# A change to a kernel

A Trainium2 kernel in raw Bass. Each change is traced through the code before it is run; then its result is given, and at the end why.

## The inputs

From the reference program:

~~~python
kernel_name = 'mk_macaron_d1_jaxref_r4_a535d3'
~~~

The reference program's inputs, by name, type and shape:

~~~text
L0_attn_x: float32 [1, 4096, 256]
L0_attn_WQ: float32 [16, 16, 256]
L0_attn_WK: float32 [16, 16, 256]
L0_attn_WV: float32 [16, 16, 256]
L0_attn_WO: float32 [16, 256, 16]
L0_ffn_W_exp: float32 [256, 1024]
L0_ffn_b_exp: float32 [1024]
L0_ffn_up_weights: float32 [10, 512, 2, 2]
L0_ffn_up_bias: float32 [1024]
L0_ffn_down_weights: float32 [10, 512, 2, 2]
L0_ffn_W_con: float32 [1024, 256]
L0_ffn_b_con: float32 [256]
L0_ffn_down_bias: float32 [256]
~~~

## The kernel

This version passes the check below. Parts that the changes do not touch are left out, as marked.

~~~python
import concourse.bass as bass
from concourse import mybir
from contextlib import ExitStack
f32 = mybir.dt.float32
f32r = mybir.dt.float32r
i32 = mybir.dt.int32
bf16 = mybir.dt.bfloat16
ALU = mybir.AluOpType
ACT = mybir.ActivationFunctionType
AX = mybir.AxisListType
S, D, H, DH = 4096, 256, 16, 16
HID, STAGES = 1024, 10
P = 128
TILE = 512
NT = S // TILE
NB = S // P
BT = TILE // P
DK = D // P
HB = HID // P
INNER = 7
DV = DH + 1
PARTS = 2
# ... lines 23 to 25 left out
SC = GROUPS * DH
# ... lines 27 to 29 left out
ORDER = [5, 4, 3, 2, 1, 0, 6, 7]
# ... lines 31 to 33 left out
LAST = {j: max(n for n, (a, _) in enumerate(CH) if a == j) for j in range(NT)}
# ... lines 35 to 37 left out
NU = len(UNITS)
UNIT_N = H * NU
GROUP = 3
GROUP_N = UNIT_N // GROUP + 1
VALUES_BEHIND = 3
FINAL_BEHIND = 3
S_BANKS = 3
P_BUFFERS = 8
C_BUFFERS = 6
FOLD_WIDTHS = (256,)
# ... lines 48 to 53 stand in the diff
H_AHEAD = 7
MX0_FIRST = (BT - 1) * BT
LAST_LEFT = len(MX0[NT - 2]) - 4
SLICE = 2 * 16
# ... lines 58 to 65 left out
def place(j):
    return (j + 2) % NT
W_LEN = w_offset(INNER)
MU_ORDER = (0, 2, 1, 3)
# ... lines 70 to 76 stand in the diff
        X = sb("X", [P, NB, D])
        OA = sb("OA", [P, NB, D])
        V = sb("V", [P, NB, H, DV])
        KT = sb("KT", [P, S])
        QT = sb("QT", [P, S])
        PG = sb("PG", [P, HB, TILE])
        PB = [PG[:, i, :] for i in range(P_BUFFERS)]
        VH = sb("VH", [P, NB, DV])
        MU, MUL = sb("MU", [P, DK, HID]), sb("MUL", [P, DK, HID])
        MD = sb("MD", [P, HB, D])
        WQ, WK, WO = (sb(n, [P, DK, D]) for n in ("WQ", "WK", "WO"))
        XN = sb("XN", [P, BT, D])
        XTH, XTL = (sb(n, [P, DK, TILE]) for n in ("XTH", "XTL"))
        X2 = sb("X2", [P, PARTS, DK, TILE])
        X2H, X2L = X2[:, 0, :, :], X2[:, 1, :, :]
        W2 = sb("W2", [P, PARTS, 3, DK, D])
        WH, WL = W2[:, 0, :, :, :], W2[:, 1, :, :, :]
        G = PG
        SP3 = [OA[:, 16 + 4 * i:20 + 4 * i, :].rearrange("p a b -> p (a b)")
               .rearrange("p (k t) -> p k t", k=PARTS) for i in range(4)]
        XN2A = OA[:, 0:BT, :]
        OS3 = sb("OS3", [P, O_BUFFERS, P])
        OS = [OS3[:, i, :] for i in range(O_BUFFERS)]
        MASK = sb("MASK", [P, TILE + 3 * P], bf16)
# ... lines 101 to 107 left out
        OB = sb("OB", [P, D])
        OB2 = OS3[:, 0:D // P, :].rearrange("p a b -> p (a b)")
        BNS = sb("BNS", [P, NB, 6])
        LN = sb("LN", [P, 4, NB])
        MEAN = sb("MEAN", [P, NB])
        RSTD = sb("RSTD", [P, NB])
        MXP = sb("MXP", [P, NB, NT])
        NEGM = sb("NEGM", [P, NB // 2])
        MP = sb("MP", [P, 2, PARTS, NB // 2])
        MT = [sb(f"MT{i}", [P, Q32]) for i in range(2)]
        PS = ctx.enter_context(nc.psum_tensor("PS", [P, 8 * 512], f32))
# ... lines 119 to 122 left out
        def y_bank(b, y=None):
            return bank((4 if y == Y_W0 else 6) + b % 2, D)
# ... lines 125 to 127 left out
            TURNS += h[:H_AHEAD] + ([("qk", (t - 1) * 4 + w) for w in range(4)] if t else []) + h[H_AHEAD:]
        def turn_bank(kind, i):
            return 2 + TURNS.index((kind, i)) % 2
        def before_in_bank(kind, i):
# ... lines 132 to 139 stand in the diff
        g_ = G[:, :, :].rearrange("p a b -> p (a b)")
        def wide(i):
# ... lines 142 to 147 stand in the diff
        FOLD_A = 2 * HB * (D + 1)
        FU, FD = fold_scratch(oa), fold_scratch(vv)
        V_TAIL = NB * H * DV - DK * D
        WV = vv[:, V_TAIL:V_TAIL + DK * D].rearrange("p (k d) -> p k d", k=DK)
        BW = D + 1
        WE = g_[:, 0:HB * BW].rearrange("p (b d) -> p b d", b=HB)
        WC = MD
# ... lines 155 to 157 left out
        AT = oa[:, FOLD_A:FOLD_A + HID]
        def wc_block(b):
            return WC[:, b, :]
        o_parts = nc.dram_tensor("o_parts", [H, Q32, S], f32).ap()
        scratch = {n: nc.dram_tensor(f"{n}_parts", [PARTS, H * DH, S], f32).ap() for n in "qk"}
        const_rdy, dve_seq, pool_seq = sem("const_rdy"), sem("dve_seq"), sem("pool_seq")
        in_up, in_down = ([sem(f"{n}{s}") for s in range(INNER)] for n in ("in_up", "in_down"))
        in_we, in_wc, in_d, in_proj, in_bias = (
            sem(n) for n in ("in_we", "in_wc", "in_d", "in_proj", "in_bias"))
        x_in = [sem(f"x_in{t}") for t in range(NT)]
        a_up, a_down = sem("a_up"), sem("a_down")
        fold_ps, mix_a, mix_v, mu_ps, mu_ev, mu_low, xt_high = (
            sem(n) for n in ("fold_ps", "mix_a", "mix_v", "mu_ps", "mu_ev", "mu_low", "xt_high"))
        at_ps, at_ev, md_ps, md_ev, gb_rdy, ob_rdy = (
            sem(n) for n in ("at_ps", "at_ev", "md_ps", "md_ev", "gb_rdy", "ob_rdy"))
        bns_done, ln_step, var_rdy, std_rdy = sem("bns_done"), sem("ln_step"), sem("var_rdy"), sem("std_rdy")
        xn_rdy, tr_ps, xt_rdy, xb_rdy = sem("xn_rdy"), sem("tr_ps"), sem("xt_rdy"), sem("xb_rdy")
        ot_rdy, x2_half = sem("ot_rdy"), sem("x2_half")
        w_high, w_low, x2_high, x2_rdy = sem("w_high"), sem("w_low"), sem("x2_high"), sem("x2_rdy")
        os_out = [sem(f"os_out{i}") for i in range(O_BUFFERS)]
        ld_o = [sem(f"ld_o{i}") for i in range(2)]
        h_ps, gelu_done, y_ps, y_ev = sem("h_ps"), sem("gelu_done"), sem("y_ps"), sem("y_ev")
        qk_ps, hi_done, parts_done = (
            sem(n) for n in ("qk_ps", "hi_done", "parts_done"))
        parts_out = [sem(f"parts_out{i}") for i in range(4)]
        v_ps, v_ev = sem("v_ps"), sem("v_ev")
        att_init = sem("att_init")
        ld_ck, ld_cq, ld_nk, ld_nq = ([sem(f"ld_{n}{t}") for t in range(NT)] for n in ("ck", "cq", "nk", "nq"))
        m_ld = [sem("m_ld0"), sem("m_ld1")]
        m_ld_n = [sem("m_ld_n0"), sem("m_ld_n1")]
        st_ps, exp_done, masked, pv_done = sem("st_ps"), sem("exp_done"), sem("masked"), sem("pv_done")
        mx_copied, fold_step, mx_folded = sem("mx_copied"), sem("fold_step"), sem("mx_folded")
        vh_rdy = [sem(f"vh_rdy{t}") for t in range(NT)]
# ... lines 191 to 196 stand in the diff
            return 2 * t - 1 if t else 0
        def seq_p(t):
            return 2 * t + 2 if t < NT - 1 else 2 * NT - 1
        def seq_f2(k):
# ... lines 201 to 208 left out
        def mx0_beside(t):
            late = [(t - 2, i) for i in range(MX0_FIRST, len(MX0[t - 2]))] if t >= 2 else []
            soon = [(t - 1, i) for i in range(min(MX0_FIRST, len(MX0[t - 1])))] if 1 <= t < NT else []
            if t == NT - 1:
                soon = soon[:LAST_LEFT]
            if t == NT:
                late = [(NT - 2, i) for i in range(LAST_LEFT, len(MX0[NT - 2]))]
            return [late[i:i + 2] for i in range(0, len(late), 2)], soon
        def pair(late, place):
            k = ("h5", "qk", "h7", "v").index(place)
            return late[k] if k < len(late) else []
        def beside_y(late, soon, t, b):
            left = [item for p in late[3 if t == NT - 1 else 4:] for item in p] if t < NT else []
            return (left[BT:] + soon)[BT * (b - 1):BT * b] if b else left[0:BT]
        x_v = x.rearrange("(t b p) d -> t p b d", p=P, b=BT)
        def tile_blocks(t):
            return slice(t * BT, (t + 1) * BT)
        def block_at(t, b):
            return slice(t * BT + b, t * BT + b + 1)
# ... lines 228 to 241 left out
        def mix_steps(down):
            order = (9, 8, 7) if down else (7, 8, 9)
            wt = DD if down else DU
            for k, s in enumerate(order):
# ... lines 246 to 251 left out
        def mix_src(down, k, b):
            if k == 0:
                return wc_block(b) if down else bank(b, BW)
            w = D if down else BW
            return (T0, T1)[k % 2][:, b, 0:w]
        def mix_dst(down, k, b):
            w = D if down else BW
            return (T1, T0)[k % 2][:, b, 0:w]
        O_SUM = bank(O_BANK, P)
# ... lines 261 to 270 left out
        VALUES_IN, first = [], 0
        for g in range(GROUP_N):
            last = min(GROUP * (g + 1) - VALUES_BEHIND, UNIT_N) if g < GROUP_N - 1 else UNIT_N
            stop = next((u + 1 for u in range(first, last) if ends_tile(u)), last)
            VALUES_IN.append(range(first, stop))
            first = stop
        def tile_ended(n):
            h, n = divmod(n, NCH)
            return [(h, j) for j in range(NT) if 0 <= h < H and LAST[j] == n]
# ... lines 280 to 288 left out
        COPY_N = {u: n for n, u in enumerate(u for u in range(MX_UNITS) if copied(u))}
# ... lines 290 to 294 left out
        def split_items(i):
            h, grp = divmod(i, 2)
            first, last = (LAST[ORDER[FIRST_ROWS - 1]] + 1) * BT if grp else 0, NU if grp else (
                LAST[ORDER[FIRST_ROWS - 1]] + 1) * BT
            return [h * NU + m - MX_AHEAD for m in range(first, last) if h * NU + m >= MX_AHEAD]
        def split_group(i):
            return split_items(i)[-1] // GROUP + 1
        def splits_in(g):
            return [(i, k) for i in range(1, 2 * H) for k in range(4) if split_group(i) + k // GROUP == g]
# ... lines 304 to 319 left out
        def _(sp):
# ... lines 321 to 332 left out
            for b, d in ((b_con, OB[:, :]), (down_b, OB2)):
                sp.dma_start(d, b.rearrange("(o d) -> o d", o=1).to_broadcast([P, D])).then_inc(in_bias, 16)
            for d, w in ((WQ, wq), (WK, wk), (WV, wv), (WO, wo)):
                sp.dma_start(d[:, :, :], w.rearrange("(k p) n -> p k n", p=P)).then_inc(in_proj, 16)
            def load_k(kt, h, c, sig):
                ts, hs = slice(c * TILE, (c + 1) * TILE), slice(h * DH, (h + 1) * DH)
                sp.dma_start(kt[0:2 * DH, ts], scratch["k"][0:2, hs, ts]).then_inc(sig, 16)
                sp.dma_start(kt[2 * DH:3 * DH, ts], scratch["k"][0:1, hs, ts]).then_inc(sig, 16)
            def load_q(qt, h, j, sig):
                ts, hs = slice(j * TILE, (j + 1) * TILE), slice(h * DH, (h + 1) * DH)
                to = slice(place(j) * TILE, (place(j) + 1) * TILE)
                sp.dma_start(qt[0:2 * DH, to], scratch["q"][0:1, hs, ts].to_broadcast([2, DH, TILE])).then_inc(sig, 16)
                sp.dma_start(qt[2 * DH:3 * DH, to], scratch["q"][1:2, hs, ts]).then_inc(sig, 16)
            def load_m(i):
                g = i % 2
                sp.wait_ge(mt_ev, i + 1)
                half = NB // 2
                c0 = (1 - g) * (S // 2)
                for to, sig in ((CQ, m_ld[g]), (NQ, m_ld_n[g])) if i >= 2 * (H - 1) else ((CQ, m_ld[g]),):
# ... lines 352 to 354 left out
            def store_sums(h, j):
                q = h * NT + RANK[j]
                sp.wait_ge(os_ev, q + 1)
                sp.dma_start(o_parts[h, :, j * TILE:(j + 1) * TILE].rearrange("v (b t) -> b v t", b=BT),
                             OS[q % O_BUFFERS][:, :]).then_inc(os_out[q % O_BUFFERS], 16)
            def load_sums(k):
                j = tile_at(k)
                q = (H - 1) * NT + k
# ... lines 363 to 365 left out
                ts = slice(j * TILE, (j + 1) * TILE)
                for i in range(DK):
                    hs = slice(i * P // DH, (i + 1) * P // DH)
                    sp.dma_start(OT[k % 2][:, i, :], o_parts[hs, 0:DH, ts]).then_inc(ld_o[k % 2], 16)
                    sp.dma_start(SUMS[k % 2][:, i, :], o_parts[hs, DH:DV, ts].to_broadcast([P // DH, DH, TILE])
                                 ).then_inc(ld_o[k % 2], 16)
            def store_part(t, w):
                part = PART_AT[w]
                sp.wait_ge(parts_done, t * 4 + w + 1 + FREE_QK)
                dst = scratch["q" if part < 2 else "k"][:, (part % 2) * P:(part % 2 + 1) * P, t * TILE:(t + 1) * TILE]
# ... lines 376 to 395 left out
            for s in range(-AHEAD, H * NCH + 3):
                for i in range(1, 2 * H):
# ... lines 398 to 400 left out
                j, c = CH[n] if h < H - 1 else (0, 1)
# ... lines 402 to 409 left out
                j, c = CH[n] if 0 <= h < H - 1 else (0, 1)
# ... lines 411 to 419 left out
                for h, j in tile_ended(s - 3):
                    if h == H - 1 and RANK[j] < 2:
# ... lines 422 to 430 left out
            for g in range(2):
                sp.wait_ge(m_ld[g], 16 * BT * H)
                sp.wait_ge(m_ld_n[g], 16 * BT)
        @block.gpsimd
        def _(pool):
# ... lines 436 to 444 left out
            nc.gpsimd.affine_select(out=MASK[:, :], in_=MASK[:, :], compare_op=ALU.is_ge, fill=-1e30, base=3 * P,
                                    pattern=[[-1, TILE + 3 * P]], channel_multiplier=1).then_inc(const_rdy, 1)
# ... lines 447 to 452 left out
            inner_product(nc.gpsimd, FD, link, in_down)
            pool.sem_inc(a_down, 1)
            def add_bias(t, n):
                pool.wait_ge(xn_rdy, n + 1)
# ... lines 457 to 464 stand in the diff
                    pool.sem_inc(passed[0], 1)
                nc.gpsimd.tensor_copy(VH[:, c * BT:(c + 1) * BT, :],
                                      V[:, c * BT:(c + 1) * BT, h, :]).then_inc(vh_rdy[c], 1)
# ... lines 468 to 475 left out
            def fold(u):
# ... lines 477 to 480 left out
                for k, w in enumerate(FOLD_WIDTHS):
                    done = steps + 3 * k
                    d = c[:, w:2 * w]
                    nc.gpsimd.tensor_tensor(d, d, c[:, 0:w], ALU.subtract).then_inc(fold_step, 1)
# ... lines 485 to 487 left out
                    last = nc.gpsimd.tensor_tensor(c[:, 0:w], d, c[:, 0:w], ALU.add)
                    if w != FOLD_WIDTHS[-1]:
                        last.then_inc(fold_step, 1)
                        pool.wait_ge(fold_step, done + 3)
                last.then_inc(mx_folded, 1)
            def copies_v_in(g):
                for u in group_units(g - 2) if g >= 2 else ():
                    h, _, j, c, k = unit(u)
                    if j == NT - 1 and k == BT - 1 and h < H - 1:
# ... lines 497 to 503 stand in the diff
                for u in items_in(g):
                    if copied(u):
                        fold(u)
                copies_v_in(g)
            def low_hidden(k):
                for b in range(HB):
                    pool.wait_ge(gelu_done, (k + NT) * HB + b + 1 + FREE_H)
                    nc.gpsimd.tensor_tensor(GL[:, b, :].bitcast(f32r), G[:, b, :], GH[:, b, :], ALU.subtract
                                            ).then_inc(gl_rdy, 1)
# ... lines 513 to 516 left out
        def _(act):
            act.sem_inc(gelu_done, FREE_H)
# ... lines 519 to 524 left out
            def std(k, cols):
                act.wait_ge(var_rdy, k + 1)
                nc.scalar.activation(LN[:, 3, cols], LN[:, 2, cols], ACT.Sqrt).then_inc(std_rdy, 1)
            def mix_a_side(down, stages, blocks=range(HB)):
                for k, b, ia, ib, wa, wb in mix_steps(down):
# ... lines 530 to 535 left out
                    nc.scalar.activation(TT[:, b, 0:D if down else BW], mix_src(down, k, ia), ACT.Copy,
                                         scale=wa).then_inc(mix_a, 1)
            std(0, slice(0, 2 * BT))
            act.wait_ge(in_d, 16)
            mix_a_side(0, (0, 1, 2))
            for n, i in enumerate(MU_ORDER):
# ... lines 542 to 547 stand in the diff
                    act.wait_ge(h_ps, n * HB + b + 1)
                    src = bank(turn_bank("h", n * HB + b) if isinstance(n, int) and n < NT else 2 + b % 4)
                    if n >= NT:
# ... lines 551 to 556 stand in the diff
                for i in range(2):
                    act.wait_ge(at_ps, i + 1)
                    nc.scalar.activation(AT[:, i * 512:(i + 1) * 512], bank(6 + i), ACT.Copy).then_inc(at_ev, 1)
                for i in range(4):
                    act.wait_ge(md_ps, i + 1)
                    nc.scalar.activation(MD[:, 2 * i:2 * i + 2, :].rearrange("p a b -> p (a b)"), bank(5 + i % 3), ACT.Copy,
                                         scale=0.5).then_inc(md_ev, 1)
            def high_weights():
                act.wait_ge(in_proj, 64)
                for i, w in enumerate((WQ, WK, WV)):
                    nc.scalar.activation(WH[:, i, :, :].bitcast(f32r), w[:, :, :], ACT.Copy
                                         ).then_inc(w_high, 1)
            def high_parts(t):
                for w in range(4):
                    act.wait_ge(parts_out[w], t * 16 + 16)
                    act.wait_ge(qk_ps, t * 4 + w + 1)
                    nc.scalar.activation(SP3[w][:, 0, :].bitcast(f32r), bank(turn_bank("qk", t * 4 + w)), ACT.Copy).then_inc(hi_done, 1)
            def take_v(t, blocks=range(BT)):
                for b in blocks:
                    act.wait_ge(v_ps, t * BT + b + 1)
                    nc.scalar.activation(V[:, t * BT + b, :, 0:DH],
                                         y_bank(b).rearrange("p (h v) -> p h v", v=DH), ACT.Copy
                                         ).then_inc(v_ev, 1)
# ... lines 580 to 585 stand in the diff
                    nc.scalar.activation(EXP_FIRST[:, :], ident[:, 0:1], ACT.Exp)
                    act.wait_ge(tr_ps, seq_p(t - 1) + 1)
                    nc.scalar.activation(X2H[:, 1, :].bitcast(f32r), bank(1), ACT.Copy).then_inc(x2_half, 1)
                if t == 0:
# ... lines 590 to 595 left out
                    gelus(0, 0, range(6, H_AHEAD))
                elif t < NT:
                    gelus(t, t, range(H_AHEAD))
                if t:
# ... lines 600 to 610 stand in the diff
                _, _, j, c, k = unit(u)
                q0 = P * k if j == c else 0
                if u >= P_BUFFERS:
                    act.wait_ge(pv_done, u - P_BUFFERS + 1)
                act.wait_ge(st_ps, u + 1)
                nc.scalar.activation(PB[u % P_BUFFERS][:, q0:TILE], bank(s_bank(u))[:, q0:TILE],
                                     ACT.Exp, scale=1.0 / DH ** 0.5).then_inc(exp_done, 1)
            def copy_maxima(u):
# ... lines 619 to 625 left out
                nc.scalar.activation(COPY[n % C_BUFFERS], bank(mx_bank(u)), ACT.Copy).then_inc(mx_copied, 1)
            def take_sums(u):
# ... lines 628 to 632 left out
                nc.scalar.activation(OS[q % O_BUFFERS][:, :], O_SUM, ACT.Copy).then_inc(os_ev, 1)
            for g in range(GROUP_N):
# ... lines 635 to 637 left out
                    if copied(u):
                        copy_maxima(u)
                for u in VALUES_IN[g]:
                    if ends_tile(u):
# ... lines 642 to 651 stand in the diff
            seq = [0]
            def link(ins):
                seq[0] += 1
                ins.then_inc(dve_seq, 1)
# ... lines 656 to 671 left out
            def finish_stats(k, cols, w, done, before_std=None, here=False):
# ... lines 673 to 675 left out
                L = [LN[:, i, 0:w] for i in range(4)]
                me, mo = BNS[:, cols, 1], BNS[:, cols, 4]
                ve, vo = BNS[:, cols, 2], BNS[:, cols, 5]
                dve.wait_ge(bns_done, done)
                nc.vector.tensor_tensor(L[0], me, mo, ALU.add)
                step(nc.vector.tensor_tensor(L[1], me, mo, ALU.subtract), 1)
                nc.vector.tensor_scalar(MEAN[:, cols], L[0], 0.5, None, ALU.mult)
                step(nc.vector.tensor_tensor(L[2], L[1], L[1], ALU.mult), 2)
                step(nc.vector.tensor_tensor(L[0], ve, vo, ALU.add), 3)
                step(nc.vector.tensor_scalar(L[1], L[0], 1.0 / D, EPS, ALU.mult, ALU.add), 4)
# ... lines 686 to 688 left out
                if here:
                    dve.wait_ge(var_rdy, k + 1)
                    r, v = RSTD[:, cols], L[2]
                    link(nc.vector.tensor_scalar(r.bitcast(i32), v.bitcast(i32), 1, None, ALU.logical_shift_right))
                    link(nc.vector.tensor_scalar(r.bitcast(i32), r.bitcast(i32), -1, RSQRT_BITS, ALU.mult, ALU.add))
                    for n in range(3):
                        link(nc.vector.tensor_tensor(L[0], r, r, ALU.mult))
                        link(nc.vector.scalar_tensor_tensor(L[1], L[0], -0.5, v, ALU.mult, ALU.mult))
                        last = nc.vector.scalar_tensor_tensor(r, L[1], 1.5, r, ALU.add, ALU.mult)
                        if n < 2:
                            link(last)
                    step(last, 5)
# ... lines 701 to 703 left out
                step(nc.vector.reciprocal(RSTD[:, cols], L[3]), 5)
            def normalize(dst, t, before):
                if before is not None:
                    dve.wait_ge(tr_ps, before)
                for b in range(BT):
                    last = nc.vector.tensor_scalar(
                        dst[:, b, :], X[:, block_at(t, b), :].rearrange("p o d -> p (o d)"),
                        MEAN[:, block_at(t, b)], RSTD[:, block_at(t, b)], ALU.subtract, ALU.mult)
                last.then_inc(xn_rdy, 1)
            def mix_v_side(down, stages, blocks=range(HB)):
                for i, (k, b, ia, ib, wa, wb) in enumerate(mix_steps(down)):
# ... lines 715 to 719 left out
                    nc.vector.scalar_tensor_tensor(mix_dst(down, k, b), mix_src(down, k, ib), wb,
                                                   TT[:, b, 0:D if down else BW], ALU.mult, ALU.add
                                                   ).then_inc(mix_v, 1)
            def scale_down():
                for k, b, ia, ib, wa, wb in mix_steps(1):
                    if k == 0:
                        nc.vector.tensor_scalar(TT[:, b, 0:D], mix_src(1, 0, ia), wa, None, ALU.mult).then_inc(mix_a, 1)
            def take_transposed_parts(t, seq):
                dve.wait_ge(tr_ps, seq + 1)
                b = tr_bank(seq) * 512
                src = PS[:, b:b + DK * 512].rearrange("p (k t) -> p k t", k=DK)
                nc.vector.tensor_copy(XTH[:, :, :].bitcast(f32r), src).then_inc(xt_high, 1)
                dve.wait_ge(xt_high, t + 1)
                nc.vector.tensor_tensor(XTL[:, :, :].bitcast(f32r), src, XTH[:, :, :], ALU.subtract
                                        ).then_inc(xt_rdy, 1)
            finish_stats(0, slice(0, 2 * BT), 2 * BT, 2 * BT)
# ... lines 736 to 739 left out
            def projected_parts(t):
                dve.wait_ge(tr_ps, seq_p(t) + 1)
                src = PS[:, 0:DK * 512].rearrange("p (k t) -> p k t", k=DK)
                nc.vector.tensor_copy(X2H[:, :, :].bitcast(f32r), src).then_inc(x2_high, 1)
                dve.wait_ge(x2_high, t + 1)
                nc.vector.tensor_tensor(X2L[:, :, :].bitcast(f32r), src, X2H[:, :, :], ALU.subtract
                                        ).then_inc(xt_rdy, 1)
            def projected_parts_last(t):
# ... lines 748 to 750 left out
                nc.vector.tensor_tensor(X2L[:, 0, :].bitcast(f32r), bank(0), X2H[:, 0, :], ALU.subtract
                                        ).then_inc(x2_rdy, 1)
                dve.wait_ge(x2_half, 1)
                nc.vector.tensor_tensor(X2L[:, 1, :].bitcast(f32r), bank(1), X2H[:, 1, :], ALU.subtract
                                        ).then_inc(xt_rdy, 1)
            def low_projections():
                for i, w in enumerate((WQ, WK, WV)):
                    dve.wait_ge(w_high, i + 1)
                    nc.vector.tensor_tensor(WL[:, i, :, :].bitcast(f32r), w[:, :, :], WH[:, i, :, :], ALU.subtract
                                            ).then_inc(w_low, 1)
            def low_weights():
                for n, i in enumerate(MU_ORDER):
                    cols = slice((i % 2) * 512, (i % 2 + 1) * 512)
                    dve.wait_ge(mu_ev, n + 1)
                    nc.vector.tensor_tensor(MUL[:, i // 2, cols].bitcast(f32r), bank(2 + n), MU[:, i // 2, cols],
                                            ALU.subtract).then_inc(mu_low, 1)
            def split_step(g, grp, k):
                i = 2 * g + grp
                nb = NB // 2
# ... lines 770 to 776 left out
                else:
# ... lines 778 to 780 left out
                    elif k == 2:
                        ins = nc.vector.tensor_tensor(mp[1].bitcast(f32r), r, mp[0], ALU.subtract)
# ... lines 783 to 785 left out
            def residual_block(t, y, b, beside=()):
                for item in beside:
                    maximum0(*item)
                dve.wait_ge(y_ps, y * BT + b + 2)
                xb = X[:, block_at(t, b), :].rearrange("p o d -> p (o d)")
                nc.vector.tensor_tensor(xb, y_bank(b, y), xb, ALU.add).then_inc(y_ev, 1)
# ... lines 792 to 795 left out
            def low_parts(t, beside):
                for w in range(4):
                    u = t * 4 + w
                    dve.wait_ge(hi_done, u + 1)
                    nc.vector.tensor_tensor(SP3[w][:, 1, :].bitcast(f32r), bank(turn_bank("qk", u)), SP3[w][:, 0, :],
                                            ALU.subtract).then_inc(parts_done, 1)
                    if w == 1:
                        for item in beside:
                            maximum0(*item)
            def maximum0(j, i):
                n, qs = MX0[j][i]
                maximum(MX0_START[j] + i, n, qs)
            def maximum(seq, n, qs, b=None):
                j, c = CH[n]
                b = 4 + qs % 2 if b is None else b
# ... lines 811 to 821 left out
            for t in range(NT + 1):
                late, soon = mx0_beside(t)
                if t == 0:
                    low_weights()
                    dve.wait_ge(mix_v, 3 * HB)
                    nc.vector.tensor_tensor(GB[:, :], T1[:, :, D], UB, ALU.add).then_inc(gb_rdy, 1)
# ... lines 828 to 834 left out
                else:
                    finish_stats(t + 1, slice((t - 1) * BT, t * BT), BT, NB + t * BT,
                                 here=t < NT)
                    normalize(XN2A, t - 1, seq_p(t - 2) + 1 if t > 1 else None)
                    for item in beside[2:]:
                        maximum0(*item)
# ... lines 841 to 844 left out
                for item in pair(late, "h5") if t < NT else late[0] + late[1]:
                    maximum0(*item)
# ... lines 847 to 853 left out
                if t:
                    low_parts(t - 1, pair(late, "qk") if t < NT else ())
                if t < NT:
                    for item in pair(late, "h7"):
                        maximum0(*item)
# ... lines 859 to 863 left out
                if t < NT:
                    for item in pair(late, "v") if t != NT - 1 else ():
                        maximum0(*item)
                    dve.wait_ge(xb_rdy, t + 1)
                    for b in range(BT):
                        beside = beside_y(late, soon, t, b)
                        residual_block(t, t, b, beside[:2] if b == BT - 1 else beside)
                        if t:
                            dve.wait_ge(y_ev, t * BT + b + 1 + FREE_Y)
                            stats(t, b)
                        if t == 0 and b == 1:
                            finish_stats(1, slice(2 * BT, NB), NB - 2 * BT, NB)
# ... lines 876 to 884 stand in the diff
                _, n, j, c, qs = unit(max_item(u))
                dve.wait_ge(mx_folded, COPY_N[u] + 1)
                nc.vector.tensor_reduce(MXP[:, BT * place(j) + qs, c:c + 1], COPY[COPY_N[u] % C_BUFFERS][:, 0:FOLD_WIDTHS[-1]],
                                        AX.X, ALU.max).then_inc(mx_red, 1)
# ... lines 889 to 898 left out
            def scaled(k):
                dve.wait_ge(ld_o[k % 2], 16 * 2 * DK * (k // 2 + 1))
# ... lines 901 to 903 left out
            def projected(k, y):
                t = tile_at(k)
                for b in range(BT):
                    residual_block(t, y, b)
                residual_stats(t, y)
                finish_stats(k + NT + 2, tile_blocks(t), BT, 2 * NB + k * BT + BT, here=k == 0)
# ... lines 910 to 918 stand in the diff
                scaled(k + 1)
                projected(k + 1, y_w(k + 1))
                normalize(XN, tile_at(k + 1), seq_f2(k) + 1)
                dve.wait_ge(xb_rdy, k + NT + 1)
# ... lines 923 to 930 left out
        def _(pe):
            mm = nc.tensor.matmul
            pe.sem_inc(y_ps, 1)
# ... lines 934 to 936 left out
            for b in range(HB):
                mm(bank(b, BW), AU[:, b * P:(b + 1) * P], WE[:, b, :], start=True, stop=True).then_inc(fold_ps, 1)
            pe.wait_ge(mix_v, HB)
            def transposes(src, src_rdy, n, seq):
# ... lines 941 to 943 left out
                for k in range(DK):
                    for b in range(BT):
                        last = nc.tensor.transpose(bank(tr_bank(seq) + k)[:, b * P:(b + 1) * P],
                                                   src[:, b, k * P:(k + 1) * P], ident[:, :])
                last.then_inc(tr_ps, 1)
            def turn_free(kind, i):
                before = before_in_bank(kind, i)
                if before and before[0] == "h":
                    pe.wait_ge(gelu_done, before[1] + 1 + FREE_H)
                elif before:
                    pe.wait_ge(parts_done, before[1] + 1 + FREE_QK)
            def fold_down():
                pe.wait_ge(a_down, 1)
                for i in range(2):
                    for k in range(4):
                        b = 4 * i + k
                        last = nc.tensor.transpose(PS[:, (6 + i) * 512 + k * P:(6 + i) * 512 + (k + 1) * P],
                                                   AD[:, b * P:(b + 1) * P], ident[:, :])
                    last.then_inc(at_ps, 1)
                pe.wait_ge(at_ev, 2)
                pe.wait_ge(mix_v, 6 * HB)
                for i in range(4):
                    if i == 3:
                        pe.wait_ge(md_ev, 1)
                    for k in range(2):
                        b = 2 * i + k
                        last = mm(bank(5 + i % 3)[:, k * D:(k + 1) * D], AT[:, b * P:(b + 1) * P],
                                  T1[:, b, 0:D], start=True, stop=True)
                    last.then_inc(md_ps, 1)
            def up_block(b, dst, beside=()):
                for k in range(DK):
                    for w, x in ((MU, XTH), (MU, XTL), (MUL, XTH)):
                        last = mm(dst, w[:, k, b * P:(b + 1) * P].bitcast(f32r), x[:, k, :].bitcast(f32r),
                                  start=(k == 0 and x is XTH and w is MU), stop=(k == DK - 1 and w is MUL))
                    if k < DK - 1:
                        for item in beside:
                            maximum0(*item)
                last.then_inc(h_ps, 1)
            def v_blocks(t, behind_v, beside=()):
                pe.wait_ge(xt_rdy, seq_p(t) + 1)
                for b in range(BT):
                    if b == 2:
                        for item in beside:
                            maximum0(*item)
# ... lines 988 to 993 left out
                    cols = slice(b * P, (b + 1) * P)
                    for k in range(DK):
                        high, low = WH[:, 2, k, :], WL[:, 2, k, :]
                        for i, (x, wt) in enumerate(((X2H, high), (X2H, low), (X2L, high))):
                            last = mm(y_bank(b), x[:, k, cols].bitcast(f32r), wt.bitcast(f32r),
                                      start=(k == 0 and i == 0), stop=(k == DK - 1 and i == 2))
                    last.then_inc(v_ps, 1)
            def y_block(b, lhs, rhs, nk, beside=(), y=None):
                for k in range(nk):
                    last = mm(y_bank(b, y), lhs[:, k, b * P:(b + 1) * P], rhs[:, k, :],
                              start=(k == 0), stop=(k == nk - 1))
                    if k % 4 == 3:
# ... lines 1006 to 1011 stand in the diff
                    for loaded in (ld_nk[j], ld_nq[j], ld_ck[j], ld_cq[j]):
                        pe.wait_ge(loaded, SLICE)
                pe.wait_ge(mx_red, seq + 1)
                n, qs = MX0[j][i]
                maximum(seq, n, qs, 4 + qs % 2, QT[:, :], KT[:, :], P)
            def maximum(seq, n, qs, b, q=NQ, k=NK, rows=SC):
                j, c = CH[n]
                w = (qs + 1) * P if j == c else TILE
                mm(bank(b, w), q[0:rows, (BT * place(j) + qs) * P:(BT * place(j) + qs + 1) * P].bitcast(f32r),
                   k[0:rows, c * TILE:c * TILE + w].bitcast(f32r), start=True, stop=True).then_inc(mx_ps, 1)
# ... lines 1022 to 1032 left out
            for n, i in enumerate(MU_ORDER):
                pe.wait_ge(mix_v, 2 * HB + 4 * (i % 2) + 4)
                for k in range(4):
                    last = nc.tensor.transpose(bank(2 + n)[:, k * P:(k + 1) * P],
                                               T1[:, (i % 2) * 4 + k, (i // 2) * P:(i // 2 + 1) * P], ident[:, :])
                last.then_inc(mu_ps, 1)
            for t in range(NT + 1):
                late, soon = mx0_beside(t)
                if t < NT:
                    pe.wait_ge(xt_rdy, seq_f(t) + 1)
                    for b in range(H_AHEAD):
# ... lines 1044 to 1048 left out
                        up_block(b, bank(turn_bank("h", t * HB + b)), pair(late, "h5") if b == H_AHEAD - 1 else ())
                else:
                    transposes(XN2A, xn_rdy, seq_p(t - 1), seq_p(t - 1))
                    for item in late[0] + late[1]:
                        maximum0(*item)
                if t:
                    if t == 1:
                        pe.wait_ge(w_low, 3)
# ... lines 1057 to 1061 left out
                    for w in range(4):
# ... lines 1063 to 1065 left out
                        cols = slice((part % 2) * P, (part % 2 + 1) * P)
                        for k in range(DK):
                            if t == NT and w == 0 and k:
                                pe.wait_ge(xt_rdy, seq_p(t - 1) + 1)
                            high, low = WH[:, part // 2, k, cols], WL[:, part // 2, k, cols]
                            for i, (wt, x) in enumerate(((high, X2H), (high, X2L), (low, X2H))):
                                last = mm(bank(turn_bank("qk", u)), wt.bitcast(f32r), x[:, k, :].bitcast(f32r),
                                          start=(k == 0 and i == 0), stop=(k == DK - 1 and i == 2))
                        last.then_inc(qk_ps, 1)
                        if t < NT and w == 1:
                            for item in pair(late, "qk"):
                                maximum0(*item)
                if t < NT:
                    for b in range(H_AHEAD, HB):
                        turn_free("h", t * HB + b)
                        up_block(b, bank(turn_bank("h", t * HB + b)), pair(late, "h7") if b == HB - 1 else ())
# ... lines 1082 to 1085 left out
                if t and t != NT - 1:
                    v_blocks(t - 1, t == NT, pair(late, "v") if t < NT else ())
                if t < NT:
                    pe.wait_ge(gelu_done, t * HB + HB + FREE_H)
                    if t == 0:
                        pe.wait_ge(md_ev, 4)
                    for b in range(BT):
                        if b < 2 and 0 < t < NT - 1:
                            pe.wait_ge(v_ev, (t - 1) * BT + b + 3 + FREE_V)
                        elif b < 2 and t == NT - 1:
                            pe.wait_ge(v_ev, (t - 1) * BT + FREE_V)
# ... lines 1097 to 1103 stand in the diff
            pe.wait_ge(att_init, 1)
            pe.wait_ge(const_rdy, 2)
            def scores(u):
                h, n, j, c, k = unit(u)
# ... lines 1108 to 1120 left out
                if u == MX_UNITS + S_BANKS:
                    pe.wait_ge(mx_red, H * NMX + FREE_MX)
# ... lines 1123 to 1128 left out
                mm(bank(s_bank(u))[:, q0:TILE], kt[0:SM, kb * P:(kb + 1) * P].bitcast(f32r),
                   qt[0:SM, place(j) * TILE + q0:(place(j) + 1) * TILE].bitcast(f32r),
                   start=True, stop=True).then_inc(st_ps, 1)
            def values(u):
# ... lines 1133 to 1141 left out
                for qs in range(kb if j == c else 0, BT):
                    last = mm(O_SUM[qs * Q32:qs * Q32 + DV, :], VH[:, c * BT + kb, :],
                              PB[u % P_BUFFERS][:, qs * P:(qs + 1) * P],
                              start=(j == c and kb == 0), stop=(c == 0 and kb == (qs if j == c else BT - 1)))
                last.then_inc(pv_done, 1)
            def y_blocks(y, blocks, lhs, rhs, nk):
                for b in blocks:
                    pe.wait_ge(y_ev, y * BT + b + 1)
                    y_block(b, lhs, rhs, nk, y=y)
# ... lines 1151 to 1159 left out
            for g in range(GROUP_N):
# ... lines 1161 to 1167 left out
                last_head = g - (H - 1) * NU // GROUP
                for b in range(BT):
                    if last_head == WO_AT[b]:
                        if b == 0:
                            pe.wait_ge(mx_red, H * NMX + FREE_MX)
                            pe.wait_ge(ot_rdy, 1)
                        y_blocks(Y_W0, (b,), XT2B, WO, DK)
                if last_head == XT_AT:
                    transposes(XN, xn_rdy, 2 * NT, seq_f2(0))
# ... lines 1177 to 1190 stand in the diff
                    pe.wait_ge(gelu_done, (k + NT) * HB + b + 1)
                    up_block(b, bank(2 + b % 4))
            pe.wait_ge(exp_done, UNIT_N)
            pe.wait_ge(os_ev, H * NT)
            for k in range(NT - 1):
                up2(k)
# ... lines 1197 to 1203 stand in the diff
            up2(NT - 1)
            y2_blocks(NT - 1, Y_LAST, range(BT))
def kernel(L0_attn_x, L0_attn_WQ, L0_attn_WK, L0_attn_WV, L0_attn_WO, L0_ffn_W_exp, L0_ffn_b_exp,
           L0_ffn_up_weights, L0_ffn_up_bias, L0_ffn_down_weights, L0_ffn_W_con, L0_ffn_b_con, L0_ffn_down_bias):
# ... lines 1208 to 1218 left out
    def heads_last(w):
        return np.asarray(w).transpose(2, 0, 1).reshape(D, H * DH)
    arrays = {
        "x": np.asarray(L0_attn_x).reshape(S, D),
# ... lines 1223 to 1233 left out
        "wo": np.asarray(L0_attn_WO).transpose(0, 2, 1).reshape(H * DH, D),
# ... lines 1235 to 1238 left out
    out = nc.dram_tensor("out", (S, D), f32, kind="ExternalOutput").ap()
    program(nc, *ins, out)
    r = run_bass_kernel_spmd(nc, [arrays], core_ids=[0])
    return r.results[0]["out"].reshape(1, S, D)
~~~

## The check

Each version is built for the chip and then run in the instruction-level simulator with its race detector on. The run must end, and the outputs must be finite and agree with the reference within bounds. A version can fail by a data race, a semaphore race, a deadlock, NaN or inf, wrong values, a read of memory that it has not written, or a refusal by the build. The simulator fills memory that was never written with NaN and refuses most reads of bytes that still belong to an earlier tile. The race detector takes semaphore waits and drains, with what follows from them, as order. Queue order serves between TensorE's matmuls and transposes, except in the row-tile case below; on another engine it does not order a compute instruction's write after an earlier compute instruction's read, whatever the distance. It also counts as data races, when nothing orders them, two engines on one PSUM bank and 32-partition quadrant, reads included; two matmuls from different row tiles of one tiling mode into one bank and quadrant; and two Pool instructions in which different Q7 cores both read or both write the same 16 partitions, the cores being counted from each operand's start partition. A wait on an engine's compute instruction covers its earlier compute instructions. Most reads of SBUF or PSUM bytes last written under another tensor's name are refused, padding included.

## Change 1, to the kernel above

~~~diff
--- before.py
+++ after.py
@@ -48,6 +48,7 @@
 FOLD_STEPS = 3 * len(FOLD_WIDTHS) - 1
 K_FIRST = {c: min(n for n, (_, a) in enumerate(CH) if a == c) for c in range(NT)}
 FIRST_ROWS = 4
+FIRST_V = NB - 2 * BT
 MX0 = [[(CH.index((j, c)), qs) for c in range(j, -1, -1) for qs in range(BT) if CH.index((j, c)) < AHEAD]
        for j in range(NT)]
 MX0_START = [sum(len(m) for m in MX0[:j]) for j in range(NT)]
@@ -70,7 +71,9 @@
 def program(nc, x, w_exp_t, up_w, outer, down_w, w_con, b_con, down_b, wq, wk, wv, wo, out):
     ctx = ExitStack()
     with ctx:
+        AT_BYTE = {}
         def sb(name, shape, dt=f32):
+            AT_BYTE[name] = nc.sbuf_base
             return ctx.enter_context(nc.sbuf_tensor(name, shape, dt))
         def sem(name):
             return ctx.enter_context(nc.semaphore(name))
@@ -132,8 +135,7 @@
             n = TURNS.index((kind, i))
             return TURNS[n - 2] if n >= 2 else None
         GH, GL = (t[:, :].rearrange("p (b t) -> p b t", b=HB) for t in (KT, QT))
-        MDH = W2[:, :, :, :, :].rearrange("p a w k d -> p (a w k d)")[:, 0:HB * D].rearrange("p (b d) -> p b d", b=HB)
-        MDL = X2[:, :, :, :].rearrange("p a k t -> p (a k t)").rearrange("p (b d) -> p b d", b=HB)
+        KEPT = W2[:, :, :, :, :].rearrange("p a w k d -> p (a w k d)")[:, 0:HB // 2 * D]
         CK, CQ, NK, NQ = KT[0:NEXT, :], QT[0:NEXT, :], KT[NEXT:P, :], QT[NEXT:P, :]
         oa = OA[:, :, :].rearrange("p a b -> p (a b)")
         vv = V[:, :, :, :].rearrange("p a b c -> p (a b c)")
@@ -142,6 +144,23 @@
             return oa[:, i * DK * TILE:(i + 1) * DK * TILE].rearrange("p (k t) -> p k t", k=DK)
         COPY = [oa[:, 5 * DK * TILE + i * TILE:5 * DK * TILE + (i + 1) * TILE] for i in range(C_BUFFERS)]
         OT, SUMS, XT2B = [wide(i) for i in range(2)], [wide(2 + i) for i in range(2)], wide(4)
+        def rounded_at(name, home, first, n):
+            return nc.alloc_sbuf_tensor_at(name, [P, n], f32, offset=AT_BYTE[home] + 4 * first)
+        GH0_OA = rounded_at("GH0_OA", "OA", BT * D, (HB - 2) * TILE)
+        GH0_V = rounded_at("GH0_V", "V", FIRST_V * H * DV, 2 * TILE)
+        MDH_V = rounded_at("MDH_V", "V", FIRST_V * H * DV + 2 * TILE, HB // 2 * D)
+        MDH_Q, MDH_K = (rounded_at(f"MDH_{w}", w, 0, DK * D) for w in ("WQ", "WK"))
+        MDL_ALL = rounded_at("MDL", "MD", 0, HB * D)
+        GL0_ALL = rounded_at("GL0", "PG", 0, HB * TILE)
+        def pieces(t, w, n):
+            return [t[:, i * w:(i + 1) * w] for i in range(n)]
+        GH0, GL0 = pieces(GH0_OA, TILE, HB - 2) + pieces(GH0_V, TILE, 2), pieces(GL0_ALL, TILE, HB)
+        MDH_HOMES = [MDH_Q[:, :], MDH_K[:, :]] + pieces(MDH_V, DK * D, 2)
+        MDH0 = [b for t in MDH_HOMES for b in pieces(t, D, 2)]
+        MDH = MDH0[0:HB // 2] + pieces(KEPT, D, HB // 2)
+        MDL = pieces(MDL_ALL, D, HB)
+        GH2, GL2 = ([t[:, b, :] for b in range(HB)] for t in (GH, GL))
+        XTH_ALL = XTH[:, :, :].rearrange("p k t -> p (k t)")
         def fold_scratch(t):
             w, a = t[:, 0:W_LEN], FOLD_A
             return dict(w=w, a=[t[:, a:a + HID], t[:, a + HID:a + 2 * HID]])
@@ -191,6 +210,7 @@
         mx_ps, mx_red, m_step, mt_ev = (sem(n) for n in ("mx_ps", "mx_red", "m_step", "mt_ev"))
         os_ev, out_done = sem("os_ev"), sem("out_done")
         mdh_rdy, mdl_rdy, gl_rdy = sem("mdh_rdy"), sem("mdl_rdy"), sem("gl_rdy")
+        gh_rdy, mdh_kept, mdh_back, ones_rdy = (sem(n) for n in ("gh_rdy", "mdh_kept", "mdh_back", "ones_rdy"))
         passed = [sem(f"passed_{e}") for e in ("pool", "dve", "pe", "sp")]
         FREE_Y, FREE_H, FREE_QK, FREE_V, FREE_MX = 2, 4, 4, 2, 2
         def seq_f(t):
@@ -457,8 +477,23 @@
                 nc.gpsimd.tensor_tensor(X[:, tile_blocks(t), :], X[:, tile_blocks(t), :],
                                         OB[:, :].unsqueeze(1).to_broadcast([P, BT, D]), ALU.add).then_inc(xb_rdy, 1)
             pool.wait_ge(ob_rdy, 1)
+            def low_second():
+                pool.wait_ge(mdh_rdy, len(MDH_HOMES))
+                pool.wait_ge(y_ps, BT + 1)
+                for i, high in enumerate(MDH_HOMES):
+                    nc.gpsimd.tensor_tensor(MDL_ALL[:, i * DK * D:(i + 1) * DK * D].bitcast(f32r),
+                                            MD[:, 2 * i:2 * i + 2, :].rearrange("p a b -> p (a b)"), high, ALU.subtract).then_inc(mdl_rdy, 1)
+            def low_gelu(t):
+                for b in range(HB):
+                    pool.wait_ge(gh_rdy, (t - 1) * HB + b + 1)
+                    nc.gpsimd.tensor_tensor(GL0[b].bitcast(f32r), G[:, b, :], GH0[b], ALU.subtract).then_inc(gl_rdy, 1)
             for t in range(NT):
                 add_bias(t, seq_f(t))
+                if t == 1:
+                    low_second()
+                if t:
+                    low_gelu(t)
+            nc.gpsimd.tensor_copy(XTH_ALL.bitcast(f32r), MDH_V[:, :]).then_inc(mdh_kept, 1)
             def copy_v(h, c):
                 if h:
                     pool.wait_ge(pv_done, (h - 1) * NU + (CH.index((NT - 1, c)) + 1) * BT)
@@ -497,7 +532,11 @@
                         copy_v(h + 1, c)
             pool.wait_ge(v_ev, NT * BT + FREE_V)
             for c in ORDER:
+                if c == FIRST_V // BT:
+                    pool.wait_ge(ones_rdy, 1)
                 copy_v(0, c)
+            pool.wait_ge(mdh_kept, 1)
+            nc.gpsimd.tensor_copy(KEPT.bitcast(f32r), XTH_ALL).then_inc(mdh_back, 1)
             for g in range(GROUP_N):
                 for u in group_units(g):
                     mask(u)
@@ -542,6 +581,15 @@
                 act.wait_ge(mu_ps, n + 1)
                 nc.scalar.activation(MU[:, i // 2, (i % 2) * 512:(i % 2 + 1) * 512].bitcast(f32r), bank(2 + n), ACT.Copy
                                      ).then_inc(mu_ev, 1)
+            def high_gelu(t, b):
+                act.wait_ge(gelu_done, t * HB + b + 1 + FREE_H)
+                nc.scalar.activation(GH0[b].bitcast(f32r), G[:, b, :], ACT.Copy).then_inc(gh_rdy, 1)
+            def high_second():
+                act.wait_ge(w_low, 3)
+                act.wait_ge(md_ev, 4)
+                for i, high in enumerate(MDH_HOMES):
+                    nc.scalar.activation(high.bitcast(f32r), MD[:, 2 * i:2 * i + 2, :].rearrange("p a b -> p (a b)"),
+                                         ACT.Copy).then_inc(mdh_rdy, 1)
             def gelus(n, y, blocks=range(HB)):
                 act.wait_ge(y_ps, y * BT + 1)
                 for b in blocks:
@@ -551,6 +599,8 @@
                         nc.scalar.activation(GH[:, b, :].bitcast(f32r), src, ACT.Gelu, bias=GB[:, b:b + 1])
                     nc.scalar.activation(G[:, b, :], src, ACT.Gelu, bias=GB[:, b:b + 1]
                                          ).then_inc(gelu_done, 1)
+                    if 0 < n < NT and b:
+                        high_gelu(n, b - 1)
             nc.scalar.activation(SQRT_FIRST[:, :], ident[:, 0:1], ACT.Gelu)
             act.wait_ge(gb_rdy, 1)
             def take_md():
@@ -580,6 +630,7 @@
             for t in range(NT + 1):
                 if t == NT:
                     nc.scalar.activation(SQRT_FIRST[:, :], ident[:, 0:1], ACT.Sqrt)
+                    act.wait_ge(mdh_kept, 1)
                     take_v(t - 2, range(BT - 1))
                     std(t + 1, slice(0, BT))
                     take_v(t - 2, range(BT - 1, BT))
@@ -600,11 +651,14 @@
                     high_parts(t - 1)
                 if t < NT:
                     gelus(t, t, range(H_AHEAD, HB))
+                    if t:
+                        high_gelu(t, HB - 1)
                 if t == 0:
                     take_md()
                     high_weights()
                     std(1, slice(0, NB - 2 * BT))
                     nc.scalar.activation(SQRT_FIRST[:, :], ident[:, 0:1], ACT.Gelu)
+                    high_second()
                 if t and t != NT - 1:
                     take_v(t - 1)
             def exponential(u):
@@ -642,10 +696,10 @@
                         take_sums(u)
             for k in range(NT - 1):
                 if k:
-                    act.wait_ge(gl_rdy, k * HB)
+                    act.wait_ge(gl_rdy, (NT - 1 + k) * HB)
                 gelus(k + NT, y_f2(k) - 1)
                 std(k + NT + 3, slice(0, BT))
-            act.wait_ge(gl_rdy, (NT - 1) * HB)
+            act.wait_ge(gl_rdy, 2 * (NT - 1) * HB)
             gelus(2 * NT - 1, Y_LAST)
         @block.vector
         def _(dve):
@@ -876,9 +930,11 @@
                             low_projections()
                             dve.wait_ge(at_ps, 2)
                             dve.wait_ge(w_low, 3)
-                            nc.vector.memset(V[:, :, :, DH:DV], 1.0)
+                            nc.vector.memset(V[:, 0:FIRST_V, :, DH:DV], 1.0)
                     if t == 0:
                         residual_stats(t, t)
+            dve.wait_ge(mdh_kept, 1)
+            nc.vector.memset(V[:, FIRST_V:NB, :, DH:DV], 1.0).then_inc(ones_rdy, 1)
             dve.wait_ge(v_ev, NT * BT + FREE_V)
             nc.vector.memset(O_SUM, 0.0).then_inc(att_init, 1)
             def final_maximum(u):
@@ -910,9 +966,7 @@
             scaled(0)
             projected(0, Y_W0)
             normalize(XN, tile_at(0), None)
-            nc.vector.tensor_copy(MDH.bitcast(f32r), MD[:, :, :]).then_inc(mdh_rdy, 1)
-            dve.wait_ge(mdh_rdy, 1)
-            nc.vector.tensor_tensor(MDL.bitcast(f32r), MD[:, :, :], MDH, ALU.subtract).then_inc(mdl_rdy, 1)
+            dve.wait_ge(mdh_back, 1)
             take_transposed_parts(NT, seq_f2(0))
             for k in range(NT - 1):
                 t = tile_at(k)
@@ -1006,6 +1060,23 @@
                         for item in beside[k // 4 * 2:k // 4 * 2 + 2]:
                             maximum0(*item)
                 last.then_inc(y_ps, 1)
+            def split_y_block(b, y, high, low, first, rest, n, beside=()):
+                products = [(i, w, g) for i in range(HB) for w, g in ((high, first), (low, first))]
+                last_low = [(i, high, rest) for i in range(HB)]
+                if b:
+                    products = [p for i in range(HB) for p in (*products[2 * i:2 * i + 2], last_low[i])]
+                else:
+                    products = products + last_low
+                cols = slice(b * P, (b + 1) * P)
+                for m, (i, w, g) in enumerate(products):
+                    if b == 0 and g is rest:
+                        pe.wait_ge(gl_rdy, n * HB + i + 1)
+                    last = mm(y_bank(b, y), g[i][:, cols].bitcast(f32r), w[i].bitcast(f32r),
+                              start=m == 0, stop=m == len(products) - 1)
+                    if m % 12 == 11:
+                        for item in beside[m // 12 * 2:m // 12 * 2 + 2]:
+                            maximum0(*item)
+                last.then_inc(y_ps, 1)
             def maximum0(j, i):
                 seq = MX0_START[j] + i
                 if i == 0:
@@ -1097,7 +1168,13 @@
                             pe.wait_ge(y_ev, t * BT + b + 1)
                         else:
                             pe.wait_ge(y_ev, t * BT + b + 1)
-                        y_block(b, G, MD, HB, beside_y(late, soon, t, b))
+                        if t:
+                            if b == 0:
+                                pe.wait_ge(gh_rdy, t * HB)
+                                pe.wait_ge(mdl_rdy, len(MDH_HOMES))
+                            split_y_block(b, None, MDH0, MDL, GH0, GL0, t - 1, beside_y(late, soon, t, b))
+                        else:
+                            y_block(b, G, MD, HB, beside_y(late, soon, t, b))
                 if t == NT - 1:
                     v_blocks(t - 1, False)
             pe.wait_ge(parts_done, 4 * NT + FREE_QK)
@@ -1177,14 +1254,7 @@
             def y2_blocks(k, y, blocks):
                 for b in blocks:
                     pe.wait_ge(y_ev, y * BT + b + 1)
-                    cols = slice(b * P, (b + 1) * P)
-                    for i in range(HB):
-                        if b == 0:
-                            pe.wait_ge(gl_rdy, k * HB + i + 1)
-                        for w, g in ((MDH, GH), (MDL, GH), (MDH, GL)):
-                            last = mm(y_bank(b, y), g[:, i, cols].bitcast(f32r), w[:, i, :].bitcast(f32r),
-                                      start=(i == 0 and w is MDH and g is GH), stop=(i == HB - 1 and g is GL))
-                    last.then_inc(y_ps, 1)
+                    split_y_block(b, y, MDH, MDL, GH2, GL2, k + NT - 1)
             def up2(k):
                 pe.wait_ge(xt_rdy, seq_f2(k) + 1)
                 for b in range(HB):
@@ -1197,7 +1267,7 @@
                 pe.wait_ge(ot_rdy, k + 2)
                 y_blocks(y_w(k + 1), range(BT), XT2B, WO, DK)
                 if k == 0:
-                    pe.wait_ge(mdl_rdy, 1)
+                    pe.wait_ge(mdh_back, 1)
                 y2_blocks(k, y_f2(k), range(BT - 1))
                 transposes(XN, xn_rdy, k + 2 * NT + 1, seq_f2(k + 1))
                 y2_blocks(k, y_f2(k), range(BT - 1, BT))
~~~

### Trace

1. Hunks in order.
- FIRST_V = 24 is added.
- `AT_BYTE` records `nc.sbuf_base` per name.
- The MDH/MDL views of W2/X2 go; `KEPT` is W2 floats 0..1024.
- New named tensors lie over OA, V, WQ, WK, MD and PG.
- New semaphores are gh_rdy, mdh_kept, mdh_back and ones_rdy.
- Pool gains `low_second`, `low_gelu` and two copies (MDH_V to XTH, XTH to KEPT).
- ACT gains `high_gelu`, `high_second` and a wait on mdh_kept; its gl_rdy counts move.
- DVE splits the ones memset and loses its MDH/MDL pair.
- PE gains `split_y_block`, used for tiles 1..7 and in `y2_blocks`; its mdl_rdy wait becomes mdh_back.

2. Do the overlays fit? OA holds 8192 floats. GH0_OA takes 1024..4096; XN2A is 0..1024 and SP3 starts at 16*256 = 4096, so it sits exactly between. V holds 32*272 = 8704. FIRST_V*272 = 6528; GH0_V is 6528..7552 and MDH_V 7552..8576. The fold scratch `a` ends at 4112+2048 = 6160, below. WV is 8192..8704, so MDH_V overlaps WV. MDH_Q and MDH_K are 512 floats each, MDL 2048 = MD, GL0 4096 = PG. The sizes allocated before these homes (32768, 34816, 16384, 2176 bytes and so on) are multiples of 128, so alignment would not shift a home from the recorded base. What `nc.sbuf_base` and the `_at` call do beyond that is not printed.

3. Can `high_second` overwrite WQ, WK or WV too early? WQ/WK/WV are read by `high_weights` on ACT and `low_projections` on DVE. The latter waits w_high and posts w_low three times; `act.wait_ge(w_low, 3)` covers both readers. MD's writes are covered by `md_ev, 4`. For a cycle: DVE needs w_high and std, both issued on ACT before `high_second`. No cycle.

4. `low_second` writes MDL over MD. PE's tile 0 blocks read MD: y_ps starts at 1, plus four gives 5 = BT+1, waited. ACT's reads are closed by mdh_rdy 4. Each Pool instruction reads MD and writes the same positions. A later reader named MD would be refused: `y_block(b, G, MD, ...)` runs only under t == 0, and `y2_blocks` uses MDL.

5. Gelu halves, t = 1. ACT writes G[0], then G[1], then `high_gelu(1,0)` waits gelu_done 8+0+1+4, which ACT itself supplies. The first call covers b = 0..6 and highs 0..5; the second covers b = 7 and high 6; then `high_gelu(t, 7)`. That is eight increments per tile, 56 in all. Pool waits (t-1)*8+b+1: 1..8 at t=1, 25..32 at t=4, 49..56 at t=7. It reads G[b] under PG and writes GL0[b] in place after ACT's read has been signalled.

6. Does the next tile overwrite GH0 or GL0 under a reader? `gelus(t, t)` waits y_ps t*4+1, so all blocks of tile t-1 are finished; block 0 of each waited every gl_rdy, so Pool's reads are also behind. Both directions close there. PG is later rewritten by exp from q0 on, and `values` reads only from qs = kb on the diagonal, so no GL0-named byte is read as PG.

7. `split_y_block`: 24 products. b = 0 runs 16 high-G products, then eight with waits n*8+i+1; b > 0 runs triples. start falls on m = 0 and stop on m = 23. The beside items come at m = 11 ([0:2]) and m = 23 ([2:4]), matching the old k = 3 and 7. Operands are [128,128] and [128,256], all SBUF, output 256 floats in one bank. PE waits gh_rdy t*8 and mdl_rdy 4, which brings mdh_rdy with it. The gl_rdy supply depends on ACT and Pool only; Pool is past `add_bias(t)`, whose xn_rdy came before the up blocks.

8. Later counts: `y2_blocks` uses n = k+7, so k = 0 waits 57..64 and low_hidden(0) supplies 57..64. ACT before k = 1 waits 64; before k = 7 waits 112 = 14*8. These agree, and only Pool increments gl_rdy.

9. Could the Pool copy into XTH hit a reader? It follows `low_gelu(7)`, that is gh_rdy 56, behind the eighth gelu of tile 7, behind the last `up_block` reading XTH. DVE's own read of XTH preceded xt_rdy. At t = 8 the `projected_parts_last` lines shown write X2, not XTH. The next XTH write is `take_transposed_parts(NT, ...)`, now behind `dve.wait_ge(mdh_back, 1)`.

10. Is the V tail freed before use? `take_v(0..5)` writes blocks 0..23 only. `take_v(6)` is at t = 8, after mdh_kept. Does mdh_kept cover PE's reads of MDH_V and GH0_V in tile 7? It does not. The cover is v_ps: `v_blocks(6)` is issued after tile 7's y blocks, and the Trainium skill (TensorE, on matmul order) states that matmuls complete in program order, so v_ps 25 implies they are done. DVE's tail memset waits mdh_kept, and DVE already waited y_ps 33 in residual_block(7, 7, 3). Pool's GH0_V reads precede mdh_kept.

11. Who writes every tail byte as V before `copy_v`? ACT writes 0:DH for blocks 24..31, then v_ev 34; DVE writes DH:DV, then ones_rdy. ORDER reaches 6 then 7 last, and the wait stands at c == 6. The first 24 blocks' ones reach Pool through DVE, PE, ACT and v_ev.

12. KEPT overwrites part of WH. Pool has waited v_ev 34, behind all v_ps, which are behind the last qk products on PE; `low_projections` is long over. Its own read of XTH waits mdh_kept. PE reads KEPT after `pe.wait_ge(mdh_back, 1)`. The order matches: MDH0[4:8] are MDH_V's four 256-float pieces, KEPT the same four. Whether an alias in lines 101 to 107 uses W2, WQ or WK during attention cannot be seen.

13. Deadlock at t = 8: ACT waits mdh_kept, which needs gh_rdy 56 and xn_rdy of tile 7, both earlier. Pool's ones_rdy wait needs DVE out of its loop, which needs ACT and PE work that mdh_kept has already released, and SP's stores of earlier parts. No ring.

14. OA floats 1024..4096 are next written by `load_sums` as OT/SUMS, behind os_ev from attention, and fully rewritten under OA before being read. The new Pool operands all lie in SBUF, start at partition 0 and keep cores on their own partitions.

15. Weighing: no fault was found. The riskiest new access is `take_v(6)` over MDH_V and GH0_V, closed by `act.wait_ge(mdh_kept, 1)` together with the v_ps wait behind tile 7's blocks. What remains is the unseen allocator behaviour and the hidden aliases. The forecast is a pass.

Verdict before the run: it passes the check (chance of passing: 84 in 100).

### Result

The version failed with a data race.

~~~text
RaceCondition: Single-core race (core 0)
READ(KT) without proper synchronization with prior op WRITE(KT) which is Activation instruction #2804, but this READ is only synchronized with Activation instructions through #2803.
Prior Instruction I-13630 : ACT Activation wait:S[h_ps]>=69 out=[dt.float32r@KT_set+2048:[[4096, 128], [1, 512]]] in=[dt.float32@PS_set+1024:[[4096, 128], [1, 512]], dt.float32@GB_set+4:[[8, 128], [1, 1]], 1, 0] func=ActivationFunctionType.Gelu 
Current Instruction I-43376 :  PE Matmult out=[dt.float32@PS_set+3072:[[4096, 128], [1, 256]]] in=[dt.float32r@W2_set:[[3072, 128], [1, 256]], dt.float32r@KT_set+2048:[[4096, 128], [1, 128]]] start_tensor_calc=False stop_tensor_calc=False tile_size=(128, 128) tile_position=(0, 0) 
~~~

## Trying a fix

PE reads KT+2048, which is `GH2[4]`, against `W2_set` offset 0, the first piece of `KEPT`, that is `MDH[4]`. The unordered write is ACT's GH gelu of block 4 in the first second-pass tile (h_ps 69 = 8*8+4+1). In `up2(0)` the last gelu_done wait is (0+8)*8+7+1 = 72. `FREE_H` supplies 4 of these, so only 68 gelus, through block 3, are covered: instruction 2803. The old `y2_blocks` waited gl_rdy for block i before any product of it, and Pool's chain brought GH with it. In `split_y_block`, block 0 now runs all 16 high products first, and gl_rdy is waited only for `rest`. Tiles 1 to 7 have the gh_rdy wait; `y2_blocks` has no counterpart. It needs gelu_done through block 7 before its b == 0 products, which keeps the new product order.

~~~diff
--- before.py
+++ after.py
@@ -1255,4 +1255,6 @@
                 for b in blocks:
                     pe.wait_ge(y_ev, y * BT + b + 1)
+                    if b == 0:
+                        pe.wait_ge(gelu_done, (k + NT + 1) * HB + FREE_H)
                     split_y_block(b, y, MDH, MDL, GH2, GL2, k + NT - 1)
             def up2(k):
~~~

The counts are 76 for k = 0 and 132 for k = 7, exactly what ACT has then supplied. Each GH write precedes its counted G gelu, so all eight blocks are covered. ACT needs only `up2(k)`, older y blocks and earlier gl_rdy, so no ring forms. The next gelu_done increment needs h_ps from `up2(k + 1)`, behind this wait. Remaining risk: a later fault in the overlays or hidden aliases, as the run stopped at this read. Chance of passing: 88 in 100.

The patched version passed the check.

The run confirms that the added wait closes the GH race; the patched version was not run on a chip. It cures the fault and keeps high products first. It orders more than the fault needs: the earliest high products of block 0 now wait for all eight gelus, where a `gelu_done` wait per block in `split_y_block` would do. "ACT needs only" is too narrow: from k = 1 on, the `std` call of the loop's previous iteration waits `var_rdy` too, which is supplied before `up2(k)`.

## Why change 1 failed

A wait guards only what is issued after it. The old `gl_rdy` wait protected the GH reads through another engine: `low_hidden` posts it only after waiting `gelu_done`, which ACT posts after its GH write. Moved behind the high products of block 0, it guards none of those reads.

On a chip the hazard is real: the Trainium skill's overview page calls unsynchronised access to one memory a real hazard, and a late gelu would leave PE multiplying old KT bytes. Whether it would be hit is not run.

The trace in hindsight. Step 7 stopped short. It wrote down that b = 0 runs "16 high-G products, then eight with waits n*8+i+1" and closed the ordering with `gh_rdy`, a wait that exists only at the t = 1..7 call. It did not ask what the second caller, `y2_blocks`, has in its place.

Step 8 then compared only totals: PE waits 57..64, Pool supplies 57..64. The totals do agree, but the wait had moved behind the reads it used to protect. Step 12 closed the reads of `KEPT` through `mdh_back` and never asked who guards the other operand of those products. Step 15 was then wrong to leave only the allocator and the hidden aliases as open: the fault lay in the printed lines.

The removed lines showed it: `pe.wait_ge(gl_rdy, k * HB + i + 1)` stood ahead of `(MDH, GH)`, not just ahead of `(MDH, GL)`. Listing what that wait covered, for this caller, would have left GH blocks 4 to 7 without one. The patched version supplies it.

To carry over. When products are reordered around a wait, or two callers are merged into one helper, list for each caller every operand the old wait covered, including those covered only through another engine, and find the wait before each operand's new first read. Matching semaphore totals do not show this.
